# A change to a kernel

A Trainium2 kernel in raw Bass. Each change is traced through the code before it is run; then its result is given, and at the end why.

## The inputs

From the reference program:

~~~python
kernel_name = 'mk_adaln_d1_jaxref_r8_998096'
_drawn_inputs = setup_inputs
def setup_inputs(seed: int=0):
    np.random.seed(seed)
    _w = jnp.asarray
    def _L0_attn_setup():
        import jax, jax.numpy as jnp
        import numpy as np
        D_MODEL = 128
        NUM_HEADS = 16
        D_K = D_MODEL // NUM_HEADS
        ROPE_THETA = 10000.0
        def _apply_rope(t):
            S, dk = (t.shape[-2], t.shape[-1])
            inv_freq = 1.0 / ROPE_THETA ** (jnp.arange(0, dk, 2) / dk)
            angles = jnp.outer(jnp.arange(S), inv_freq)
            cos = jnp.repeat(jnp.cos(angles), 2, axis=-1).astype(t.dtype)
            sin = jnp.repeat(jnp.sin(angles), 2, axis=-1).astype(t.dtype)
            t_even = t[..., 0::2]
            t_odd = t[..., 1::2]
            t_rot = jnp.stack([-t_odd, t_even], axis=-1).reshape(t.shape)
            return t * cos + t_rot * sin
        key = jax.random.key(seed)
        kx, kq, kk, kv, ko = jax.random.split(key, 5)
        B, S = (4, 256)
        std = (2.0 / (D_MODEL + D_MODEL)) ** 0.5
        def w(k):
            return jax.random.truncated_normal(k, -3.0, 3.0, (D_MODEL, D_MODEL), jnp.float32) * std
        return {'x': jax.random.normal(kx, (B, S, D_MODEL), jnp.float32), 'Wq': w(kq), 'Wk': w(kk), 'Wv': w(kv), 'Wo': w(ko)}
    _L0_attn_in = _L0_attn_setup()
    def _L0_ffn_setup():
        import jax, jax.numpy as jnp
        import numpy as np
        import math
        N_EXP = 8
        TOP_K = 2
        CAPACITY_FACTOR = 1.25
        def _capacity(num_tokens):
            cap = math.floor(TOP_K * CAPACITY_FACTOR * num_tokens / N_EXP)
            cap += cap % 2
            return int(cap)
        key = jax.random.key(seed)
        k1, k2, k3, k4 = jax.random.split(key, 4)
        B, C, d = (4, 128, 128)
        x = jax.random.normal(k1, (B, C, d), dtype=jnp.float32)
        w_g = jax.random.normal(k2, (d, N_EXP), dtype=jnp.float32) * 0.02
        c_fc = jax.random.normal(k3, (N_EXP, d, 4 * d), dtype=jnp.float32) * 0.02
        c_proj = jax.random.normal(k4, (N_EXP, 4 * d, d), dtype=jnp.float32) * 0.02
        return {'x': x, 'w_g': w_g, 'c_fc': c_fc, 'c_proj': c_proj}
    _L0_ffn_in = _L0_ffn_setup()
    _L0_c = _w((lambda *s: np.random.randn(*s).astype(np.float32) * 0.05)(1, 128))
    _L0_wmod = _w((lambda *s: np.random.randn(*s).astype(np.float32) * 0.05)(128, 6 * 128) * 128 ** (-0.5))
    _d = {'L0_attn_x': _L0_attn_in['x'], 'L0_attn_Wq': _L0_attn_in['Wq'], 'L0_attn_Wk': _L0_attn_in['Wk'], 'L0_attn_Wv': _L0_attn_in['Wv'], 'L0_attn_Wo': _L0_attn_in['Wo'], 'L0_ffn_w_g': _L0_ffn_in['w_g'], 'L0_ffn_c_fc': _L0_ffn_in['c_fc'], 'L0_ffn_c_proj': _L0_ffn_in['c_proj'], 'L0_c': _L0_c, 'L0_wmod': _L0_wmod}
    _x0 = _d['L0_attn_x']
    _d['L0_attn_x'] = jax.random.normal(jax.random.fold_in(jax.random.key(seed), 1), (1, 2048, 128), dtype=_x0.dtype)
    del _x0
    return _d
def setup_inputs(seed=0):
    import zlib
    import numpy as np
    out = dict(_drawn_inputs(seed))
    spreads = {}
    factors = {'L0_attn_Wq': 2.929,
     'L0_attn_Wk': 2.835,
     'L0_ffn_w_g': 6.83,
     'L0_ffn_c_fc': 6.067,
     'L0_ffn_c_proj': 5.962}
    for name, (base, spread) in spreads.items():
        noise = np.random.default_rng([zlib.crc32(name.encode()), seed]).standard_normal(out[name].shape)
        drawn = base * np.exp(spread * noise) if base else spread * noise
        out[name] = jnp.asarray(drawn.astype(out[name].dtype))
    for name, factor in factors.items():
        out[name] = (out[name] * factor).astype(out[name].dtype)
    return out
~~~

## The kernel

This version passes the check below. Parts that the changes do not touch are left out, as marked.

~~~python
import numpy as np
import concourse.bass as bass
from concourse import mybir
from contextlib import ExitStack
P = 128
S = 2048
D = 128
H = 16
DK = D // H
NT = S // P
QB = 512
NB = S // QB
# ... lines 13 to 19 stand in the diff
F = 4 * D
NF = F // P
CAP = 2 * int(1.25 * S) // E
CT = CAP // P
NSLOT = E * CAP
ROW = D + 2
NOWHERE = 1e6
SCALE = float(DK) ** -0.5
EPS = 1e-5
TERMS = [(0, 0), (0, 1), (1, 0), (1, 1), (0, 2), (2, 0)]
ROWS = DK * len(TERMS)
KROWS = ROWS + 3
# ... lines 32 to 45 stand in the diff
            pieces.append(((0, 1), i, QB * b, keys))
# ... lines 47 to 79 stand in the diff
    EXTRA = {"xt": (0.44, 0.65), "q": (1.72, 1.2), "k": (1.72, 1.2), "v": (0.86, 0.5), "norm": (0.88, 1.0),
             "ot": (0.44, 0.5), "wo": (0.86, 2.7), "h2t": (0.44, 0.65), "logit": (1.0, 5.0), "rank": (0.6, 6.0),
             "negmax": (0.06, 0.25)}
    def __init__(self):
        self.plan = [("ln", 0), ("xt", 0), ("mod", 0), ("q", 0), ("k", 0), ("ln", 1), ("mod", 1)] + projections(1)[:4]
        self.plan += [("v", 0), ("v", 1)]
        self.pe = self.dve = self.act = self.pool = 0.0
# ... lines 87 to 93 stand in the diff
        self.unit = -1
    def switch(self, mode):
        return self.SWITCH if mode != self.mode else 0.0
    def issue(self, mode, at, busy):
        self.mode = mode
        self.pe = at + busy
        return self.pe + self.DRAIN + self.SEEN
    def d_start(self, mode, ready=0.0):
        return max(self.pe + self.switch(mode), self.d_free[self.nd % DW], ready)
    def a_start(self, banks, mode, ready=0.0):
# ... lines 104 to 109 left out
    def a_use(self, seen, pace, last):
        start = max(self.act, seen)
        self.act = start + pace
        self.a_free[self.na % AW] = start + last + 0.06
        self.na += 1
        return start + last
    def piece(self, u, n, at):
        pairs, i, k0, keys = max_pieces(u)[n]
        masked = k0 + keys == P * (i + 1)
        columns = len(pairs) * keys
        seen = self.issue(self.ROW, at, columns / 2400 + 0.004 * len(pairs) + 0.112 * masked * len(pairs))
        self.d_use(seen, 0.064 + columns / 480, 0.155 + columns / 480)
        self.plan.append(("max", u, n))
        if n == len(max_pieces(u)) - 1:
            self.plan.append(("maxend", u))
            self.dve += 0.3
# ... lines 126 to 153 stand in the diff
            return self.d_start(self.FULL, chain[0])
        if step[0] in A_KIND:
            return self.a_start(1, self.FULL, chain[0])
        return max(self.pe, chain[0])
    def chain_step(self, chain, at):
        step = chain[1].pop(0)
        kind = step[0]
        self.plan.append(step)
        end = at
        if kind in D_KIND:
            busy, use = self.EXTRA[kind]
            self.d_use(self.issue(self.FULL, at, busy), use, use)
            end = self.dve + (2.0 if kind == "wo" else 0.1)
        elif kind in A_KIND:
            busy, use = self.EXTRA[kind]
            end = self.a_use(self.issue(self.FULL, at, busy), use, use + 0.1) + 0.1
            if kind == "negmax":
                self.score_ready[step[1]] = end + FLIGHT
# ... lines 172 to 177 stand in the diff
            self.rows_in[step[1]] = end + 14.0
        chain[0] = end
        if not chain[1]:
# ... lines 181 to 197 stand in the diff
                t = len(self.exp_end)
                if u in self.score_ready and (t < PR or len(self.av_end) > (t - PR + 1) // GH):
                    at_score = self.a_start(2, self.ROW, self.score_ready[u])
                    if t >= PR:
                        at_score = max(at_score, self.av_end[(t - PR + 1) // GH] - 0.4)
            chain = min(self.chains, key=lambda c: (self.chain_start(c), c[0])) if self.chains else None
            at_chain = self.chain_start(chain) if chain else never
            at_av, end_av = never, never
# ... lines 206 to 211 stand in the diff
                raise ValueError("nothing can go on")
# ... lines 213 to 219 stand in the diff
            elif at_score <= near:
# ... lines 221 to 238 left out
            else:
                self.piece(*pieces.pop(0), at_max)
        for part in groups:
# ... lines 242 to 257 stand in the diff
                continue
            self.aring[s] = len(self.bank_use)
            if s[0] != "score":
# ... lines 261 to 271 stand in the diff
    st = Steps()
    plan, dring, aring = st.plan, st.dring, st.aring
# ... lines 274 to 278 left out
    with ctx:
        def sb(name, shape, dt=f32):
            return ctx.enter_context(nc.sbuf_tensor(name, shape, dt))
        def sem(name):
            return ctx.enter_context(nc.semaphore(name))
        X = sb("X", [P, NT, D])
        XN = sb("XN", [P, NT, ROW])
        hT = sb("hT", [P, S])
        KS = sb("KS", [P, NPAIR, S], bf16)
        QP = sb("QP", [P, NPAIR, 2, QB], bf16)
        VX = sb("VX", [P, NT, H, DK + 1])
        PRB = sb("PRB", [P, PR, QB])
# ... lines 291 to 294 left out
        OT = sb("OT", [P, NG, QB])
        RT = sb("RT", [P, 2, 3, QB])
# ... lines 297 to 307 left out
        half = sb("half", [P, NT])
# ... lines 309 to 311 left out
        mask_i = sb("mask_i", [P, 2, P], bf16)
        mask_c = sb("mask_c", [P, 2, P], bf16)
# ... lines 314 to 324 stand in the diff
        I8 = sb("I8", [P, MAXR, 8], u32)
# ... lines 326 to 335 left out
        row_id = sb("row_id", [P, TOPK, NT])
        row_u = sb("row_u", [P, TOPK, NT], u32)
        wt = sb("wt", [P, 3, MAXR])
        empty = sb("empty", [P, CT, ROW])[:, :, :]
        XK = sb("XK", [P, MAXR, ROW])
        On = sb("On", [P, TB, D])
        OnT = sb("OnT", [P, QB])
        flat = KS[:, :, :].rearrange("p a s -> p (a s)").bitcast(f32)
        XB = flat[:, 0:2 * CT * ROW].rearrange("p (n t d) -> p n t d", n=2, t=CT)
        XBT = flat[:, 3 * CAP:5 * CAP].rearrange("p (n s) -> p n s", n=2)
# ... lines 346 to 351 left out
        SC = [ctx.enter_context(nc.psum_tensor(f"score{i}", [P, QB], f32)) for i in range(3)]
        AV = ctx.enter_context(nc.psum_tensor("av", [P, QB], f32))
# ... lines 354 to 360 left out
        wg_in, zero_out, parts_zero = sem("wg_in"), sem("zero_out"), sem("parts_zero")
        k_first_put = sem("k_first_put")
# ... lines 363 to 369 stand in the diff
        dve_const = sem("dve_const")
        act_silu = sem("act_silu")
# ... lines 372 to 374 left out
        modt_ok, modb_ok = sem("modt_ok"), sem("modb_ok")
        d_full, d_free = [sem(f"d_full{i}") for i in range(DW)], [sem(f"d_free{i}") for i in range(DW)]
# ... lines 377 to 384 stand in the diff
        scattered, xk_ok = sem("scattered"), sem("xk_ok")
        xb_in = [sem(f"xb_in{i}") for i in range(2)]
# ... lines 387 to 394 left out
        def wait_full(eng, step):
            if step[0] in D_KIND:
                r = dring[step]
                eng.wait_ge(d_full[r % DW], 2 * (r // DW + 1))
                return WK[:, 2 * (r % DW):2 * (r % DW) + 2, :]
            r = aring[step]
            eng.wait_ge(a_full[r % AW], r // AW + 1)
            return SC[r % AW]
        def wait_read(eng, step):
            if step[0] in D_KIND:
                eng.wait_ge(d_free[dring[step] % DW], dring[step] // DW + 1)
            else:
                eng.wait_ge(a_read, st.areads[step])
        def wait_bank(eng, r):
            kind, count = st.bank_use[r]
            eng.wait_ge(exped if kind == "exp" else a_read, count)
        def slot_free(step):
# ... lines 412 to 417 stand in the diff
        def puts(b):
# ... lines 419 to 428 left out
        def _(sp):
# ... lines 430 to 450 left out
            def expand(b):
# ... lines 452 to 466 left out
                for n, pairs in enumerate((slice(0, NPAIR // 2), slice(NPAIR // 2, NPAIR))):
                    for par in range(2):
                        sp.dma_start(KS[64 * par:64 * par + ROWS, pairs, cols],
                                     k_pairs[par, :, pairs, cols]).then_inc((qk_got, qk_more)[n][b], 16)
                        if b < 2:
# ... lines 472 to 484 stand in the diff
                for par in range(2):
                    sp.dma_start(QP[64 * par:64 * par + ROWS, :, b % 2, :],
                                 q_pairs[par, :, :, QB * b:QB * (b + 1)]).then_inc(qk_got[b], 16)
            def load_w2(n):
                two = slice(2 * n, 2 * n + 2)
# ... lines 490 to 500 left out
            def swap_masks():
                sp.wait_ge(const_ok, 2)
                for half in range(2):
                    other = slice(64 * (1 - half), 64 * (1 - half) + 64)
                    for mask in (mask_i, mask_c):
                        sp.dma_start(mask[64 * half:64 * half + 64, 1, :], mask[other, 0, :]).then_inc(mask_in, 16)
# ... lines 507 to 515 stand in the diff
                    if s[1] == 0:
# ... lines 517 to 547 left out
        def _(pool):
            g = nc.gpsimd
            n = [0]
            def chain(ins):
                n[0] += 1
                ins.then_inc(pool_step, 1)
                pool.wait_ge(pool_step, n[0])
# ... lines 555 to 596 left out
            for s in plan:
# ... lines 598 to 612 left out
                elif s[0] == "split":
# ... lines 614 to 628 left out
                    else:
                        g.tensor_scalar(parts(i, b, 2), r, 1.0, 1.0, ALU.mult, ALU.mult).then_inc(parts_ok, 1)
# ... lines 631 to 642 stand in the diff
                    g.tensor_copy(nmp_r[2], by_head[2]).then_inc(nmp_ok, 1)
                    if u < E // 2:
                        pool.wait_ge(dve_const, 2)
                        for e in (2 * u, 2 * u + 1):
# ... lines 647 to 653 stand in the diff
                                        MODB[:, 1:2, :].to_broadcast([P, NF, D]), ALU.mult).then_inc(w2_ok, 1)
                        gates += 1
                elif s[0] == "h2":
                    b = s[1]
                    first, nt = BATCHES[b]
                    pool.wait_ge(stats2_ok, first + nt)
                    rstd_of(1, slice(first, first + nt))
                elif s[0] == "h2t":
                    b = s[1]
                    first, nt = BATCHES[b]
                    tiles = slice(first, first + nt)
                    own = slice(xk_tile(first), xk_tile(first) + nt)
                    if first >= MAXR:
                        pool.wait_ge(scattered, 16 * TOPK * MAXR)
                    pool.wait_ge(h2_ok, b + 1)
                    g.tensor_copy(XK[:, own, 0:D], XN[:, tiles, 0:D]).then_inc(xk_ok, 1)
                    g.tensor_copy(XK[:, own, D], row_id[:, 1, tiles]).then_inc(xk_ok, 1)
                elif s[0] == "scatter":
                    _, b, m = s
                    first, nt = ROUTES[b]
                    if m == 0:
                        pool.wait_ge(rows_ok, b + 1)
                        pool.wait_ge(zero_out, 16 * E)
                    if b >= 1 and m == 0:
                        pool.wait_ge(scattered, 16 * (TOPK * first))
                    k, t = 1 - m // nt, m % nt
                    row = XN[:, first + t, :] if k == 0 else XK[:, xk_tile(first + t), :]
                    g.indirect_dma_start(out=slots_x[:, :],
                                         out_offset=bass.IndirectOffsetOnAxis(
                                             ap=put_at[:, b % 2, k * nt + t:k * nt + t + 1], axis=0),
                                         in_=row, in_offset=None, bounds_check=NSLOT - 1,
                                         oob_is_err=False).then_inc(scattered, 16)
# ... lines 686 to 697 left out
        def _(act):
# ... lines 699 to 701 left out
            for s in plan:
# ... lines 703 to 732 left out
                elif s[0] == "v":
# ... lines 734 to 736 left out
                    a.activation(VX[:, TB * b:TB * (b + 1), :, 0:DK],
                                 w[:, 0:QB].rearrange("p (t h d) -> p t h d", t=TB, h=H),
                                 ACT.Copy).then_inc(a_read, 1)
# ... lines 740 to 771 stand in the diff
                        wait_full(act, ("wo", s[1] - 1))
                    wide = P * BATCHES[s[1]][1]
# ... lines 774 to 794 left out
        def _(dve):
            v = nc.vector
            n = [0]
            def chain(ins):
                n[0] += 1
                ins.then_inc(dve_step, 1)
                dve.wait_ge(dve_step, n[0])
            for s in plan:
# ... lines 803 to 853 left out
                elif kind in ("q", "k"):
# ... lines 855 to 867 left out
                    if i:
# ... lines 869 to 873 left out
                        if b == 0:
                            v.memset(AV[:, :], 0.0).then_inc(dve_const, 1)
                            chain(v.memset(empty, 0.0))
                            v.memset(empty[:, :, D:D + 1], NOWHERE).then_inc(dve_const, 1)
                elif kind == "max":
# ... lines 879 to 904 stand in the diff
                    strips = w.rearrange("p n (h r) -> p n h r", h=H)
                    if t == 0 and 1 <= b < NB:
                        wait_full(dve, ("ot", b - 1))
                    at = on_tile(b, t)
# ... lines 909 to 948 left out
                elif kind == "rank":
                    b = s[1]
                    first_tile, nt = ROUTES[b]
                    tiles = slice(first_tile, first_tile + nt)
                    own = slice(xk_tile(first_tile), xk_tile(first_tile) + nt)
                    w = wait_full(dve, s)[:, 0, :]
                    flat_n = E * TOPK * nt
                    local, total = w[:, 0:flat_n], w[:, flat_n:2 * flat_n]
                    fl, earlier, oh = incl_s[:, 0:flat_n], before_s[:, 0:flat_n], OH_s[:, 0:flat_n]
                    incl = fl.rearrange("p (e k t) -> p e k t", e=E, k=TOPK)
                    choice = oh.rearrange("p (e k t) -> p e k t", e=E, k=TOPK)
                    first = first_s[:, 0:E * nt].rearrange("p (e t) -> p e t", e=E)
# ... lines 961 to 1002 left out
                    dve.wait_ge(ediff_ok, b + 1)
                    dve.wait_ge(xk_ok, 2 * (b + NB - 1))
                    chain(v.tensor_scalar(wt[:, 2, 0:nt], wt[:, 1, 0:nt], 1.0, None, ALU.add))
                    chain(v.reciprocal(XN[:, tiles, D + 1], wt[:, 2, 0:nt]))
                    chain(v.tensor_tensor(XK[:, own, D + 1], XN[:, tiles, D + 1], wt[:, 1, 0:nt], ALU.mult))
                    dve.sem_inc(rows_ok, 1)
            for e in range(E + 1):
                if e < E:
                    dve.wait_ge(xbt_ps, e + 1)
# ... lines 1012 to 1046 left out
        def _(pe):
            t_ = nc.tensor
            def take(step):
                r = dring[step]
                if r >= DW:
                    pe.wait_ge(d_free[r % DW], r // DW)
                return WK[:, 2 * (r % DW):2 * (r % DW) + 2, :], d_full[r % DW]
# ... lines 1054 to 1059 left out
            for s in plan:
# ... lines 1061 to 1090 left out
                elif kind == "v":
# ... lines 1092 to 1096 left out
                        last = t_.matmul(w[:, t * P:(t + 1) * P], hT[:, (TB * b + t) * P:(TB * b + t + 1) * P],
                                         wsb[:, 2, :], start=True, stop=True)
# ... lines 1099 to 1110 stand in the diff
                        pe.wait_ge(mask_in, 16 * 4)
                    for n, a in enumerate(pairs):
                        done = n == len(pairs) - 1
                        for half in range(2):
                            rows = slice(64 * half, 64 * half + ROWS)
# ... lines 1116 to 1120 left out
                        for part in range(2 if ends else 0):
                            for half in range(2):
# ... lines 1123 to 1125 left out
                                if done and part == 1:
                                    last.then_inc(ok, 1)
                elif kind == "negmax":
# ... lines 1129 to 1193 stand in the diff
                            last = t_.transpose(w[:, n, g * P:(g + 1) * P], OT[:, g, q:q + P], ident[:, :])
                        last.then_inc(ok, 1)
                elif kind == "ot":
                    b = s[1]
                    w, ok = take_bank(s)
# ... lines 1199 to 1291 left out
def kernel(**inputs):
# ... lines 1293 to 1304 left out
    for name, a in arrays.items():
        args.append(nc.dram_tensor(name, a.shape, _mybir.dt.from_np(a.dtype), kind="ExternalInput").ap())
    args.append(nc.dram_tensor("out_dram", (1, S, D), _mybir.dt.float32, kind="ExternalOutput").ap())
# ... lines 1308 to 1310 left out
~~~

## The check

Each version is built for the chip and then run in the instruction-level simulator with its race detector on. The run must end, and the outputs must be finite and agree with the reference within bounds. A version can fail by a data race, a semaphore race, a deadlock, NaN or inf, wrong values, a read of memory that it has not written, or a refusal by the build. The simulator fills memory that was never written with NaN and refuses most reads of bytes that still belong to an earlier tile.

## Change 1, to the kernel above

~~~diff
--- before.py
+++ after.py
@@ -13,7 +13,6 @@
 TB = QB // P
 GH = 4
 NG = H // GH
-NU = NB * NG
 NPAIR = H // 2
 E = 8
 TOPK = 2
@@ -32,14 +31,20 @@
 DW = 2
 AW = 3
 PR = 16
-D_KIND = ("mod", "q", "k", "max", "norm", "wo", "logit", "rank", "tail")
+D_KIND = ("mod", "q", "k", "max", "norm", "wo", "logit", "rank")
 A_KIND = ("xt", "v", "negmax", "ot", "h2t", "score")
+QW = 256
+NC = S // QW
+UT = QW // P
+NU = NC * NG
+MB = 4
 def units():
-    return [(b, g) for b in range(NB) for g in range(NG)]
+    return [(c, g) for c in range(NC) for g in range(NG)]
 def max_pieces(u):
-    b, _ = units()[u]
+    c, _ = units()[u]
     pieces = []
-    for i in range(TB * b, TB * (b + 1)):
+    for i in range(UT * c, UT * (c + 1)):
+        b = i // TB
         pieces += [((a,), i, k0, QB) for k0 in range(0, QB * b, QB) for a in range(GH // 2)]
         keys = P * (i + 1) - QB * b
         if 2 * keys <= QB:
@@ -47,33 +52,28 @@
         else:
             pieces += [((a,), i, QB * b, keys) for a in range(GH // 2)]
     return pieces
-def first_column(u, kt):
-    return P * max(0, kt - TB * units()[u][0])
-AV_WIDE = 256
-def av_columns(u, kt):
-    q0 = first_column(u, kt)
-    return [(max(q0, lo), lo + AV_WIDE) for lo in range(0, QB, AV_WIDE) if q0 < lo + AV_WIDE]
-BATCHES = [(TB * b, TB) for b in range(NB - 1)] + [(TB * (NB - 1), TB // 2), (TB * (NB - 1) + TB // 2, TB // 2)]
-HALF = BATCHES[-1][0] - 1
+def on_diagonal(u, kp):
+    return kp == units()[u][0]
+def key_columns(u, kp):
+    return [(0, 0, QW), (QW, P, QW)] if on_diagonal(u, kp) else [(0, 0, QW), (QW, 0, QW)]
+def score_columns(u, kp):
+    at, lo, hi = key_columns(u, kp)[1]
+    return at + hi - lo
+BATCHES = [(TB * b, TB) for b in range(NB - 1)] + [(TB * (NB - 1), UT), (TB * (NB - 1) + UT, UT)]
+BATCH_AFTER = {2 * b + 1: b for b in range(NB - 1)} | {NC - 2: NB - 1, NC - 1: NB}
 ROUTES = [(0, TB * (NB - 1))] + BATCHES[NB - 1:]
 MAXR = ROUTES[0][1]
 def epilogue(b):
     steps = [("norm", b, t) for t in range(0, BATCHES[b][1], 2)] + [("ot", b), ("wo", b), ("h2", b), ("h2t", b)]
-    return steps + (routing(max(0, b - NB + 2)) if b >= NB - 2 else [])
+    return steps + (routing(b - NB + 2) if b >= NB - 2 else [])
 def routing(r):
     return [("logit", r), ("rank", r)] + [("scatter", r, m) for m in range(TOPK * ROUTES[r][1])]
-def last_epilogues():
-    one, two = epilogue(NB - 1), epilogue(NB)
-    order = [("ot", one), ("norm", two), ("wo", one), ("ot", two), ("h2", one), ("wo", two), ("h2t", one), ("h2", two),
-             ("logit", one), ("rank", one), ("h2t", two), ("logit", two), ("scatter", one), ("rank", two),
-             ("scatter", two)]
-    return [step for kind, steps in order for step in steps if step[0] == kind]
 def projections(b):
     steps = [("xn", b), ("xt", b), ("q", b), ("k", b)]
     if b >= 2:
         steps += [("split", b, n) for n in range(12)]
     return steps + [("v", b)]
-LAUNCH_AT = {2: 2, 3: 6}
+LAUNCH_AT = {2: 4, 3: 12}
 class Planner:
     ROW, COL, FULL = "row", "col", "full"
     SWITCH, DRAIN, SEEN = 0.1, 0.165, 0.095
@@ -87,7 +87,7 @@
         self.mode = self.ROW
         self.d_free, self.a_free = [0.0] * DW, [0.0] * AW
         self.nd = self.na = 0
-        self.exp_end, self.av_end = [], []
+        self.exp_end, self.av_end, self.evac_end = [], [], {-1: 0.0}
         self.score_ready = {}
         self.chains = []
         self.rows_in = {}
@@ -126,28 +126,33 @@
             self.pool = max(self.pool, self.dve + 0.1) + 1.5
             self.chains.append([self.pool + 0.1, [("negmax", u)]])
     def scores(self, u, kt, a, at):
-        wide = QB - first_column(u, kt)
-        seen = self.issue(self.ROW, at, wide / 2400 + 0.004 + 0.112 * (kt >= TB * units()[u][0]))
+        wide = score_columns(u, kt)
+        seen = self.issue(self.ROW, at, wide / 2400 + 0.008 + 0.112 * (not MASK_POOL and on_diagonal(u, kt)))
         for half in range(2):
-            self.exp_end.append(self.a_use(seen, 0.05 + wide / 1200, 0.17 + wide / 1200) + 0.06)
+            end = self.a_use(seen, 0.05 + wide / 1200, 0.17 + wide / 1200) + 0.06
+            if MASK_POOL and half and on_diagonal(u, kt):
+                self.pool = end = max(self.pool, end) + 1.0
+                self.exp_end[-1] = end
+            self.exp_end.append(end)
         self.plan.append(("score", u, kt, a))
     def av_time(self, part):
         u, kt, n = part
-        lo, hi = av_columns(u, kt)[n]
+        _, lo, hi = key_columns(u, kt)[n]
         return (hi - lo) / 600 - 0.02
     def avs(self, part, at):
         u, kt, n = part
         seen = self.issue(self.COL, at, self.av_time(part))
         self.plan.append(("av",) + part)
-        if n < len(av_columns(u, kt)) - 1:
+        if n == 0:
             return
         self.av_end.append(seen)
-        b, g = units()[u]
-        if kt == TB * (b + 1) - 1:
+        c, g = units()[u]
+        if kt == c:
             self.plan.append(("evac", u))
-            self.act = max(self.act, seen) + 0.5
-            if g == NG - 1:
-                self.chains.append([self.act + 0.2, epilogue(b)])
+            self.act = max(self.act, seen) + 0.27
+            self.evac_end[u] = self.act + 0.18
+            if g == NG - 1 and c in BATCH_AFTER:
+                self.chains.append([self.act + 0.2, epilogue(BATCH_AFTER[c])])
     def chain_start(self, chain):
         step = chain[1][0]
         if step[0] in D_KIND:
@@ -172,6 +177,9 @@
         elif kind in ("xn", "h2"):
             self.act = max(self.act, at) + 0.9
             end = self.act + 0.2
+        elif kind == "scatter":
+            self.pool = max(self.pool, at) + 1.3
+            end = self.pool + 1.0
         elif kind == "split":
             self.pool = max(self.pool, at) + 1.0
             end = self.pool
@@ -181,17 +189,16 @@
             self.chains.remove(chain)
     def run(self):
         pieces = [(u, n) for u in range(NU) for n in range(len(max_pieces(u)))]
-        scores = [(u, kt, a) for u in range(NU) for kt in range(TB * (units()[u][0] + 1)) for a in range(GH // 2)]
-        groups = [(u, kt, n) for u in range(NU) for kt in range(HALF + 1 if u == NU - 1 else TB * (units()[u][0] + 1))
-                  for n in range(len(av_columns(u, kt)))]
+        scores = [(u, kp, a) for u in range(NU) for kp in range(units()[u][0] + 1) for a in range(GH // 2)]
+        groups = [(u, kp, n) for u in range(NU) for kp in range(units()[u][0] + 1) for n in range(2)]
         while pieces or scores:
             if pieces and pieces[0][0] > self.unit:
                 self.unit = pieces[0][0]
                 self.chains += [[self.pe, projections(b)] for b, first in LAUNCH_AT.items() if first == self.unit]
             never = float("inf")
             at_max = self.d_start(self.ROW) if pieces else never
-            if pieces and pieces[0][1] == 0 and pieces[0][0] % NG == 0 and pieces[0][0] >= 2 * NG:
-                at_max = max(at_max, self.rows_in.get(pieces[0][0] // NG, never))
+            if pieces and pieces[0][1] == 0 and pieces[0][0] % (2 * NG) == 0 and pieces[0][0] >= 4 * NG:
+                at_max = max(at_max, self.rows_in.get(pieces[0][0] // (2 * NG), never))
             at_score = never
             if scores:
                 u, kt, a = scores[0]
@@ -206,6 +213,8 @@
             done = len(self.av_end)
             if groups and len(self.exp_end) >= GH * (done + 1):
                 at_av = max(self.pe + self.switch(self.COL), self.exp_end[GH * (done + 1) - 1])
+                if groups[0][1:] == (0, 0):
+                    at_av = max(at_av, self.evac_end[groups[0][0] - 1])
                 end_av = at_av + self.av_time(groups[0]) + self.SWITCH
             soon = min(at_max, at_score, at_chain, at_av)
             if soon == never:
@@ -213,7 +222,11 @@
             near = soon + NEAR
             if at_chain <= near and at_chain - chain[0] > AGE:
                 self.chain_step(chain, at_chain)
+            elif self.mode == self.COL and at_av <= near and groups[0][2] and end_av <= min(at_score, at_max) + JOIN:
+                self.avs(groups.pop(0), at_av)
             elif at_score <= near and self.act - at_score < CALM:
+                self.scores(*scores.pop(0), at_score)
+            elif at_score <= near and pieces and scores and pieces[0][0] - scores[0][0] > AHEAD:
                 self.scores(*scores.pop(0), at_score)
             elif at_max <= near and (self.dve - at_max < CALM or at_score > near):
                 self.piece(*pieces.pop(0), at_max)
@@ -242,16 +255,17 @@
             self.avs(part, self.pe)
         while self.chains:
             self.chain_step(self.chains[0], self.chain_start(self.chains[0]))
-        self.plan += [("evac", NU - 1), ("norm", NB - 1, 0), ("tail", 0)] + last_epilogues()
         return self.plan
-NEAR, CALM, LATE, LATE_D, HOLD = 0.15, 0.6, 0.1, 0.6, 0.5
-FLIGHT, AGE = 4.2, 1.5
-LOADS_FROM = 8
+NEAR, CALM, LATE, LATE_D, HOLD, JOIN = 0.02, 1.0, 0.0, 0.3, 0.8, -1.0
+FLIGHT, AGE = 4.2, 3.0
+MASK_POOL = True
+AHEAD = 1
+LOADS_FROM, GATES_FROM = 16, 23
 class Steps:
     def __init__(self):
         self.plan = Planner().run()
         self.dring = {s: n for n, s in enumerate(x for x in self.plan if x[0] in D_KIND)}
-        self.aring, self.areads, self.tile = {}, {}, {}
+        self.aring, self.areads, self.tile, self.diag = {}, {}, {}, {}
         self.bank_use = []
         for s in self.plan:
             if s[0] not in A_KIND:
@@ -261,11 +275,12 @@
                 self.areads[s] = len(self.areads) + 1
                 self.bank_use.append(("read", self.areads[s]))
                 continue
-            _, u, kt, a = s
+            _, u, kp, a = s
             for half in range(2):
-                j = 2 * a + half
-                self.tile[u, kt, j] = len(self.tile)
+                self.tile[u, kp, 2 * a + half] = len(self.tile)
                 self.bank_use.append(("exp", len(self.tile)))
+            if on_diagonal(u, kp):
+                self.diag[u, kp, a] = len(self.diag) + 1
 def block_kernel(nc, x, Wq, Wk, Wv, Wo, w_g, c_fc, c_proj, c, wmod, cos_t, sin_t, pad_t, out):
     f32, bf16, u32 = mybir.dt.float32, mybir.dt.bfloat16, mybir.dt.uint32
     ALU, ACT, AX = mybir.AluOpType, mybir.ActivationFunctionType, mybir.AxisListType
@@ -314,11 +329,11 @@
         identb = mask_i[:, 0, :]
         before = sb("before", [P, P])
         ones = sb("ones", [P, P])
-        mpart = sb("mpart", [P, 2, GH * TB, NB])
-        mx = sb("mx", [P, 2, GH * TB])
-        nm = sb("nm", [P, 2, 3, GH * TB])
-        nmp = sb("nmp", [P, 2, 2, GH // 2, 3, TB], bf16)
-        mrow = sb("mrow", [3 * GH * TB, 2, P], bf16)
+        mpart = sb("mpart", [P, MB, GH * UT, NB])
+        mx = sb("mx", [P, MB, GH * UT])
+        nm = sb("nm", [P, MB, 3, GH * UT])
+        nmp = sb("nmp", [P, MB, 2, GH // 2, 3, UT], bf16)
+        mrow = sb("mrow", [3 * GH * UT, MB, P], bf16)
         rl = sb("rl", [P, 2, H])
         LG = sb("LG", [P, MAXR, E])
         T8 = sb("T8", [P, MAXR, 8])
@@ -363,7 +378,7 @@
         qk_put = [sem(f"qk_put{b}") for b in range(NB)]
         qk_got = [sem(f"qk_got{b}") for b in range(NB)]
         qk_more = [sem(f"qk_more{b}") for b in range(NB)]
-        m_got = [sem(f"m_got{i}") for i in range(2)]
+        m_got = [sem(f"m_got{i}") for i in range(MB)]
         const_ok = sem("const_ok")
         pool_step = sem("pool_step")
         dve_step = sem("dve_step")
@@ -377,8 +392,8 @@
         a_full, a_read = [sem(f"a_full{i}") for i in range(AW)], sem("a_read")
         roped, parts_ok = sem("roped"), sem("parts_ok")
         mx_ok, nmp_ok, mrow_ok = sem("mx_ok"), sem("nmp_ok"), sem("mrow_ok")
-        exped, av_ok, evaced = (
-            sem(n) for n in ("exped", "av_ok", "evaced"))
+        exped, masked, av_ok, evaced = (
+            sem(n) for n in ("exped", "masked", "av_ok", "evaced"))
         stats2_ok, h2_ok = sem("stats2_ok"), sem("h2_ok")
         wo_ok, w2_ok = sem("wo_ok"), sem("w2_ok")
         diff_ok, ediff_ok, oh_ok, rows_ok = (sem(n) for n in ("diff_ok", "ediff_ok", "oh_ok", "rows_ok"))
@@ -412,6 +427,9 @@
             return d_free[dring[step] % DW]
         def xk_tile(t):
             return t % MAXR
+        def norm_of(c):
+            b = next(b for b, (first, nt) in enumerate(BATCHES) if first <= UT * c < first + nt)
+            return ("norm", b, UT * c - BATCHES[b][0])
         def on_tile(b, t):
             return (BATCHES[b][0] + t) % TB
         N_FIRST = sum(part == 0 for _, part in TERMS)
@@ -472,13 +490,14 @@
                             sp.dma_start(QP[64 * par:64 * par + ROWS, pairs, b, :],
                                          q_pairs[par, :, pairs, cols]).then_inc((qk_got, qk_more)[n][b], 16)
             def put_negmax(u):
-                b, g = units()[u]
+                c, g = units()[u]
                 sp.wait_ge(mrow_ok, u + 1)
+                at = QW * (c % 2)
                 for n in range(GH):
                     par, a = n // 2, n % 2
-                    sp.dma_start(QP[64 * par + ROWS:64 * par + KROWS, 2 * g + a, b % 2, :]
-                                 .rearrange("r (i q) -> r i q", i=TB),
-                                 mrow[3 * TB * n:3 * TB * (n + 1), u % 2, :]).then_inc(m_got[u % 2], 16)
+                    sp.dma_start(QP[64 * par + ROWS:64 * par + KROWS, 2 * g + a, c // 2 % 2, at:at + QW]
+                                 .rearrange("r (i q) -> r i q", i=UT),
+                                 mrow[3 * UT * n:3 * UT * (n + 1), u % MB, :]).then_inc(m_got[u % MB], 16)
             def reload_q(b, t):
                 sp.wait_ge(exped, t + 1)
                 sp.wait_ge(qk_put[b], 16 * puts(b))
@@ -507,9 +526,10 @@
             went = 0
             reload_after = {}
             for b in range(2, NB):
-                u = NG * (b - 1) - 1
-                last = ("score", u, TB * (b - 1) - 1, GH // 2 - 1)
-                reload_after[max(last, ("split", b, 11), key=plan.index)] = (b, st.tile[u, TB * (b - 1) - 1, GH - 1])
+                kp = 2 * (b - 1) - 1
+                u = NG * (kp + 1) - 1
+                last = ("score", u, kp, GH // 2 - 1)
+                reload_after[max(last, ("split", b, 11), key=plan.index)] = (b, st.tile[u, kp, GH - 1])
             for s in plan:
                 if s in (("k", 0), ("k", 1), ("split", 2, 11), ("split", 3, 11)):
                     expand(s[1])
@@ -631,12 +651,12 @@
                 elif s[0] == "maxend":
                     u = s[1]
                     pool.wait_ge(mx_ok, u + 1)
-                    if u >= 2:
-                        pool.wait_ge(mrow_ok, u - 1)
-                    nm_r = [nm[:, u % 2, r, :] for r in range(3)]
-                    nmp_r = [nmp[:, u % 2, :, :, r, :].rearrange("p n a i -> p a n i") for r in range(3)]
-                    by_head = [x.rearrange("p (a n i) -> p a n i", n=2, i=TB) for x in nm_r]
-                    chain(g.tensor_scalar(nm_r[0], mx[:, u % 2, :], -1.0, 1.0, ALU.mult, ALU.mult))
+                    if u >= MB:
+                        pool.wait_ge(mrow_ok, u - MB + 1)
+                    nm_r = [nm[:, u % MB, r, :] for r in range(3)]
+                    nmp_r = [nmp[:, u % MB, :, :, r, :].rearrange("p n a i -> p a n i") for r in range(3)]
+                    by_head = [x.rearrange("p (a n i) -> p a n i", n=2, i=UT) for x in nm_r]
+                    chain(g.tensor_scalar(nm_r[0], mx[:, u % MB, :], -1.0, 1.0, ALU.mult, ALU.mult))
                     for r in range(2):
                         chain(g.tensor_copy(nmp_r[r], by_head[r]))
                         chain(g.tensor_tensor(by_head[r + 1], by_head[r], nmp_r[r], ALU.subtract))
@@ -647,7 +667,16 @@
                             pool.dma_start(slots_x[e * CAP:(e + 1) * CAP, :].rearrange("(p t) d -> p t d", p=P),
                                            empty).then_inc(zero_out, 16)
                 elif s[0] == "score":
-                    if s[1] >= 2 * NG + 2 and gates < E:
+                    _, u, kp, a = s
+                    if on_diagonal(u, kp):
+                        t = st.tile[u, kp, 2 * a + 1]
+                        pool.wait_ge(exped, t + 1)
+                        for h in range(2):
+                            tile = PRB[:, (t - 1 + h) % PR, 0:2 * QW].rearrange("p (n q) -> p n q", n=2)[:, :, 0:P]
+                            last = g.affine_select(out=tile, in_=tile, compare_op=ALU.is_ge, fill=0.0, base=0,
+                                                   pattern=[[0, 2], [1, P]], channel_multiplier=-1)
+                        last.then_inc(masked, 1)
+                    elif u >= GATES_FROM and gates < E:
                         if gates == 0:
                             pool.wait_ge(w2_in, 16 * E // 2)
                         g.tensor_tensor(W2[:, gates], W2[:, gates],
@@ -740,32 +769,31 @@
                 elif s[0] == "negmax":
                     u = s[1]
                     w = wait_full(act, s)
-                    if u >= 2:
-                        act.wait_ge(m_got[u % 2], 16 * GH * (u // 2))
-                    a.activation(mrow[:, u % 2, :], w[0:3 * GH * TB, 0:P // 2].bitcast(bf16),
-                                 ACT.Copy).then_inc(a_read, 1)
+                    if u >= MB:
+                        act.wait_ge(m_got[u % MB], 16 * GH * (u // MB))
+                    a.activation(mrow[:, u % MB, :], w[0:3 * GH * UT, 0:P // 2].bitcast(bf16), ACT.Copy).then_inc(a_read, 1)
                     wait_read(act, s)
                     act.sem_inc(mrow_ok, 1)
                 elif s[0] == "score":
-                    _, u, kt, pair = s
-                    q0 = first_column(u, kt)
+                    _, u, kp, pair = s
+                    wide = score_columns(u, kp)
                     for half in range(2):
-                        t = st.tile[u, kt, 2 * pair + half]
+                        t = st.tile[u, kp, 2 * pair + half]
                         if t >= PR:
                             act.wait_ge(av_ok, (t - PR) // GH + 1)
                         if t == 0:
                             wait_full(act, ("mod", 1))
                         r = aring[s] + half
                         act.wait_ge(a_full[r % AW], r // AW + 1)
-                        a.activation(PRB[:, t % PR, q0:QB], SC[r % AW][:, q0:QB], ACT.Exp, scale=SCALE).then_inc(exped, 1)
+                        a.activation(PRB[:, t % PR, 0:wide], SC[r % AW][:, 0:wide], ACT.Exp, scale=SCALE).then_inc(exped, 1)
                 elif s[0] == "evac":
                     u = s[1]
-                    b, g = units()[u]
-                    before_unit = sum(TB * (bb + 1) for bb, _ in units()[:u])
-                    act.wait_ge(av_ok, before_unit + (HALF if u == NU - 1 else TB * (b + 1) - 1) + 1)
-                    if b >= 1:
-                        wait_full(act, ("norm", b - 1, TB - 2))
-                    a.activation(OT[:, g, :], AV[:, :], ACT.Copy).then_inc(evaced, 1)
+                    c, g = units()[u]
+                    act.wait_ge(av_ok, sum(cc + 1 for cc, _ in units()[:u + 1]))
+                    if c >= 2:
+                        wait_full(act, norm_of(c - 2))
+                    a.activation(OT[:, g, QW * (c % 2):QW * (c % 2) + QW], AV[:, QW * (u % 2):QW * (u % 2) + QW],
+                                 ACT.Copy).then_inc(evaced, 1)
                 elif s[0] == "ot":
                     w = wait_full(act, s)
                     if 1 <= s[1] < NB:
@@ -879,26 +907,21 @@
                     _, u, m = s
                     pairs, i, k0, keys = max_pieces(u)[m]
                     w = wait_full(dve, s)
-                    part = mpart[:, u % 2, :, k0 // QB].rearrange("p (a n i) -> p n a i", n=2, i=TB)
+                    part = mpart[:, u % MB, :, k0 // QB].rearrange("p (a n i) -> p n a i", n=2, i=UT)
                     if len(pairs) == 1:
-                        v.tensor_reduce(part[:, :, pairs[0], i % TB], w[:, :, 0:keys], AX.X,
+                        v.tensor_reduce(part[:, :, pairs[0], i % UT], w[:, :, 0:keys], AX.X,
                                         ALU.max).then_inc(slot_free(s), 1)
                     else:
-                        v.tensor_reduce(part[:, :, :, i % TB],
+                        v.tensor_reduce(part[:, :, :, i % UT],
                                         w[:, :, 0:2 * keys].rearrange("p n (a k) -> p n a k", k=keys),
                                         AX.X, ALU.max).then_inc(slot_free(s), 1)
                 elif kind == "maxend":
                     u = s[1]
                     wait_read(dve, ("max", u, len(max_pieces(u)) - 1))
-                    if u >= 2:
-                        dve.wait_ge(nmp_ok, u - 1)
-                    v.tensor_reduce(mx[:, u % 2, :], mpart[:, u % 2, :, 0:units()[u][0] + 1], AX.X,
+                    if u >= MB:
+                        dve.wait_ge(nmp_ok, u - MB + 1)
+                    v.tensor_reduce(mx[:, u % MB, :], mpart[:, u % MB, :, 0:units()[u][0] // 2 + 1], AX.X,
                                     ALU.max).then_inc(mx_ok, 1)
-                elif kind == "tail":
-                    w = wait_full(dve, s)[:, 0, :]
-                    dve.wait_ge(evaced, NU)
-                    second = OT[:, NG - 1, QB // 2:QB]
-                    v.tensor_tensor(second, second, w[:, QB // 2:QB], ALU.add).then_inc(slot_free(s), 1)
                 elif kind == "norm":
                     _, b, t = s
                     w = wait_full(dve, s)
@@ -1099,12 +1122,13 @@
                     last.then_inc(ok, 1)
                 elif kind == "max":
                     _, u, m = s
-                    b, g = units()[u]
+                    c, g = units()[u]
+                    b = c // 2
                     pairs, i, k0, keys = max_pieces(u)[m]
                     w, ok = take(s)
-                    if m == 0 and g == 0:
+                    if m == 0 and g == 0 and c % 2 == 0:
                         pe.wait_ge(qk_got[b], 16 * 4)
-                    if m == 0 and g == NG // 2:
+                    if m == 0 and g == NG // 2 and c % 2 == 0:
                         pe.wait_ge(qk_more[b], 16 * (4 if b < 2 else 2))
                     ends = k0 + keys == P * (i + 1)
                     if u == 0 and m == 0:
@@ -1129,65 +1153,48 @@
                     u = s[1]
                     w, ok = take_bank(s)
                     pe.wait_ge(nmp_ok, u + 1)
-                    t_.transpose(w[0:3 * GH * TB, 0:P // 2].bitcast(bf16),
-                                 nmp[:, u % 2].rearrange("p n a r i -> p (n a r i)"), identb).then_inc(ok, 1)
+                    t_.transpose(w[0:3 * GH * UT, 0:P // 2].bitcast(bf16),
+                                 nmp[:, u % MB].rearrange("p n a r i -> p (n a r i)"), identb).then_inc(ok, 1)
                 elif kind == "score":
-                    _, u, kt, a = s
-                    b, g = units()[u]
-                    q0 = first_column(u, kt)
-                    if u == 0 and kt == 0 and a == 0:
+                    _, u, kp, a = s
+                    c, g = units()[u]
+                    if u == 0 and kp == 0 and a == 0:
                         pe.wait_ge(ones_in, 32)
-                    if kt == 0 and a == 0:
-                        pe.wait_ge(m_got[u % 2], 16 * GH * (u // 2 + 1))
+                    if kp == 0 and a == 0:
+                        pe.wait_ge(m_got[u % MB], 16 * GH * (u // MB + 1))
                     banks = [take_bank(s, half) for half in range(2)]
-                    for half, (w, ok) in enumerate(banks):
-                        rows = slice(64 * half, 64 * half + KROWS)
-                        last = t_.matmul(w[:, q0:QB], KS[rows, 2 * g + a, kt * P:(kt + 1) * P],
-                                         QP[rows, 2 * g + a, b % 2, q0:QB], start=True, stop=kt < TB * b)
-                        if kt < TB * b:
-                            last.then_inc(ok, 1)
-                    for part in range(2 if kt >= TB * b else 0):
+                    for n, (at, lo, hi) in enumerate(key_columns(u, kp)):
+                        kt, q0 = 2 * kp + n, QW * (c % 2)
                         for half, (w, ok) in enumerate(banks):
-                            rows = slice(64 * half, 64 * half + 64)
-                            last = t_.matmul(w[:, q0:q0 + P], mask_c[rows, part, :], mask_i[rows, part, :],
-                                             start=False, stop=part == 1)
-                            if part == 1:
+                            rows = slice(64 * half, 64 * half + KROWS)
+                            last = t_.matmul(w[:, at:at + hi - lo], KS[rows, 2 * g + a, kt * P:(kt + 1) * P],
+                                             QP[rows, 2 * g + a, c // 2 % 2, q0 + lo:q0 + hi], start=True, stop=True)
+                            if n == 1:
                                 last.then_inc(ok, 1)
                 elif kind == "av":
-                    _, u, kt, n = s
-                    b, g = units()[u]
-                    lo, hi = av_columns(u, kt)[n]
-                    pe.wait_ge(exped, st.tile[u, kt, GH - 1] + 1)
-                    if u == 0 and kt == 0:
+                    _, u, kp, n = s
+                    c, g = units()[u]
+                    pe.wait_ge(exped, st.tile[u, kp, GH - 1] + 1)
+                    if on_diagonal(u, kp):
+                        pe.wait_ge(masked, st.diag[u, kp, GH // 2 - 1])
+                    if u == 0 and kp == 0 and n == 0:
                         pe.wait_ge(dve_const, 1)
-                    if g == 0 and kt == TB * b:
-                        wait_read(pe, ("v", b))
-                    if kt == 0 and u >= 1:
+                    if g == 0 and on_diagonal(u, kp):
+                        wait_read(pe, ("v", c // 2))
+                    if kp == 0 and n == 0 and u >= 1:
                         pe.wait_ge(evaced, u)
+                    at, lo, hi = key_columns(u, kp)[n]
+                    to = QW * (u % 2)
                     for j in range(GH):
-                        last = t_.matmul(AV[32 * j:32 * j + DK + 1, lo:hi], VX[:, kt, GH * g + j, :],
-                                         PRB[:, st.tile[u, kt, j] % PR, lo:hi], start=(kt == 0 and n == 0),
-                                         stop=(kt == (HALF if u == NU - 1 else TB * (b + 1) - 1)), skip_group_check=True)
-                    if hi == QB:
+                        last = t_.matmul(AV[32 * j:32 * j + DK + 1, to + lo:to + hi], VX[:, 2 * kp + n, GH * g + j, :],
+                                         PRB[:, st.tile[u, kp, j] % PR, at:at + hi - lo], start=(kp == 0 and n == 0),
+                                         stop=(kp == c and n == 1), skip_group_check=True)
+                    if n == 1:
                         last.then_inc(av_ok, 1)
-                elif kind == "tail":
-                    w, ok = take(s)
-                    w = w[:, 0, :]
-                    tail = range(HALF + 1, NT)
-                    pe.wait_ge(exped, len(st.tile))
-                    for kt in tail:
-                        q0 = first_column(NU - 1, kt)
-                        for j in range(GH):
-                            last = t_.matmul(w[32 * j:32 * j + DK + 1, q0:QB], VX[:, kt, H - GH + j, :],
-                                             PRB[:, st.tile[NU - 1, kt, j] % PR, q0:QB], start=(kt == tail[0]),
-                                             stop=(kt == tail[-1]))
-                    last.then_inc(ok, 2)
                 elif kind == "norm":
                     _, b, t = s
                     w, ok = take(s)
-                    pe.wait_ge(evaced, min(NG * (b + 1), NU))
-                    if b == NB:
-                        wait_read(pe, ("tail", 0))
+                    pe.wait_ge(evaced, NG * (BATCHES[b][0] + t + 2) // UT)
                     for n in range(2):
                         q = (BATCHES[b][0] + t + n) % TB * P
                         for g in range(NG):
~~~

### Trace

1. Hunks in order.
   - Constants: "tail" leaves `D_KIND`. `QW=256, NC=8, UT=2, NU=32, MB=4` enter.
   - `units`, `max_pieces` and `key_columns` go to 256-query units with paired key tiles. `BATCH_AFTER` is added, `last_epilogues` is removed and `LAUNCH_AT` doubles.
   - The Planner changes times for scores, avs, scatter and evac, plus its priority constants.
   - `Steps` adds `diag`.
   - `mpart, mx, nm, nmp, mrow` and `m_got` go to four slots. `masked` is added.
   - `put_negmax` and the reload points move. Pool gets `affine_select`.
   - ACT changes negmax, exp and evac. DVE changes max and maxend and loses tail. PE changes max, negmax, score, av and norm and loses tail.

2. Max pieces. For c=0, i=0,1 and b=0: keys are 128 and 256, both in the paired form. For c=7, i=14,15 and b=3: k0=0,512,1024 for each pair, then 384 or 512 keys per pair at k0=1536. `mpart` index k0//QB runs 0..3, and maxend reads `0:units()[u][0] // 2 + 1` = 0:4. At c=1 it reads 0:1, and pieces for i=2,3 write index 0. Every byte read is written. `i % UT` gives 0,1.

3. Negmax layout. nmp per unit is 2*2*3*2 = 24 columns, the transpose gives 24 rows, and mrow has 24 rows. For n=3 the DMA takes rows 18:24, six rows of 128, into `[3, 2, 128]`; r is outer and i inner on both sides. The destination `at` is 0 or 256 in buffer `c // 2 % 2`.

4. Four-slot reuse. Could DVE overwrite mx before Pool read it? At u=4 it waits nmp_ok ≥ 1, so unit 0 is done. Pool at u=4 waits mrow_ok ≥ 1, so transpose and copy of unit 0 are over before nmp[0] is rewritten. ACT at u=4 waits m_got[0] ≥ 64, the four DMAs of unit 0. PE at u=4 waits 128. One unit's puts alone are in flight per semaphore, so partial counts from two units cannot mix. At u=31 the values are 16*4*7=448 for ACT and 512 for PE.

5. Negmax rows in QP for u=16 overwrite those read by scores of c=0. PE issues those scores before transpose 16, and the Trainium skill's TensorE page states that matmuls complete in program order. The chain a_full → mrow_ok → SP orders the DMA. c=1 uses the other half.

6. Reload of Q. For b=2: kp=1, u=7, the last unit of c=1, which is the last user of buffer 0. For b=3: kp=3, u=15. Both match `c // 2 % 2`. The planner holds u=16 and u=24 on `rows_in`, and `pieces[0][0] - scores[0][0] > AHEAD` keeps scores close behind the maxima, so the last score of u=7 sits well before max 16.

7. Score columns. Off the diagonal: (0:256) and (256:512), one 2 KiB bank. On the diagonal: second matmul writes 256:384 with queries 128:256, and exp reads 0:384. Both have start=True. The second clears the bank's bits, but the PSUM page says bits and not data are cleared, and no later matmul adds there. Nothing unwritten is read.

8. Mask. Tile view `[:, :, 0:P]` gives columns 0:128 and 256:384. The value q − p ≥ 0 is kept, with p the key: diagonal block of tile 2c with queries 0:128, and of tile 2c+1 with queries 128:256. Columns 128:256 are tile 2c against later queries, all legal. SBUF only, so Pool may do it. `pool.wait_ge(exped, t + 1)` covers both halves. `last.then_inc(masked, 1)` covers two selects: each core finishes its share of the first before its share of the second, and completion needs all cores. The av waits diag of a=1, hence all four tiles.

9. Can exp of a still unmasked future key overflow? The maximum is causal. Logits after scale have spread near 8, with rows up to about 12. In row 0 a gap of some 50 to 60 is plausible, below 88. Later tiles have a high running maximum. The select replaces the entries by 0. This looks finite, though by estimate.

10. PRB ring. Four tiles per (u,kp), one av_ok per (u,kp) at n=1. At t=16, ACT waits av_ok ≥ 1. This agrees.

11. AV. Unit u uses half u%2 and starts at kp=0,n=0 with the full 256 columns; the c=0 diagonal n=1 adds to columns 128:256, bits set. Does start=True hurt the other half? Its group is stopped and `pe.wait_ge(evaced, u)` shows it evacuated, so no bank conflict with ACT either. Rows between heads come from the memset under dve_const. Evac waits: u=0 gives 1, u=4 gives 4+2=6. These match.

12. OT. c=2 waits norm_of(0)=("norm",0,0), c=3 ("norm",0,2), c=6 ("norm",2,0), c=7 ("norm",2,2). PE norm waits 4*(first+t+2)//2: 4, 8, ..., 28 for b=3, 32 for b=4. Each equals the evacs of its chunk. Norms start a chain right after c=1,3,5, well before the next chunk's evac.

13. Removed waits: those of tail guarded the second accumulator, which is gone. ("norm", 4) no longer needs it, since the plain evac holds the full sum.

14. Is Pool order safe between chains? h2t(3) waits `scattered, 16 * TOPK * MAXR` = 384, all 24 scatters of route 0, which are in chain epilogue(2). If the planner put h2t(3) before the last of them, Pool would hang. The model charges 2.3 µs per scatter, about 55 µs, after about 28 µs of norm to rank: last near 83 µs after c=5 ends. c=6 takes about 53 µs of exp, but max work on DVE is about 14 to 17 µs a unit plus about 16 µs of epilogue, so near 80 µs, with h2t(3) some 10 µs later. The margin is thin, and the choice lines of the planner are left out; a misorder is not shown.

15. rank(1) waits xk_ok 8 and rank(2) 10, matching h2t counts. Rank(2) rewriting put_at[0] follows rank(1)'s wait for xk_ok 8, so it follows h2t(3), which waited for route 0's scatters. scatter(2,0) waits 16*28.

16. Gates: non-diagonal scores from u=23 give 10 steps there alone, so all eight run; loads start at 16. Space: mrow grows 512 bytes, the other slots keep their size (mpart 4*8*4*4=512 as before).

17. Weighing: data, counts and shapes close. The riskiest new access is av reading tiles that Pool rewrites, closed by `pe.wait_ge(masked, st.diag[u, kp, GH // 2 - 1])`. The one open risk is a plan-order deadlock at h2t(3). The forecast is a pass.

Verdict before the run: it passes the check (chance of passing: 72 in 100).

### Result

The version deadlocked.

~~~text
DeadlockException: Deadlock detected!
simulate(): machine quiescent with 19 timeline(s) still parked — deadlock:
  core 0 I-1151: parked on SemWait { wait: SyncWait { sync_type: semaphore, id: 175, ant_name: Some("scattered"), wait_mode: sem_ge_imm, wait_value: Some(384), wait_reg: None }, receive_overhead_ns: 8 }
  core 0 I-3263: parked on SemWait { wait: SyncWait { sync_type: semaphore, id: 154, ant_name: Some("a_full0"), wait_mode: sem_ge_imm, wait_value: Some(185), wait_reg: None }, receive_overhead_ns: 4 }
  core 0 I-343: parked on SemWait { wait: SyncWait { sync_type: semaphore, id: 162, ant_name: Some("mrow_ok"), wait_mode: sem_ge_imm, wait_value: Some(31), wait_reg: None }, receive_overhead_ns: 0 }
  core 0 I-4513: parked on SemWait { wait: SyncWait { sync_type: semaphore, id: 150, ant_name: Some("d_full0"), wait_mode: sem_ge_imm, wait_value: Some(300), wait_reg: None }, receive_overhead_ns: 7 }
[cut]
~~~

## Trying a fix

Step 14 found this. `scattered` 384 on I-1151 is Pool at `h2t` of batch 3, ahead of route 0's last scatter; the `a_full0`, `mrow_ok` and `d_full0` waits are victims. The plan must put all of `epilogue(3)` behind the unfinished scatter chain.

~~~diff
--- before.py
+++ after.py
@@ -153,5 +153,9 @@
             self.evac_end[u] = self.act + 0.18
             if g == NG - 1 and c in BATCH_AFTER:
-                self.chains.append([self.act + 0.2, epilogue(BATCH_AFTER[c])])
+                routed = [chain for chain in self.chains if chain[1][-1][0] == "scatter"]
+                if routed:
+                    routed[-1][1] += epilogue(BATCH_AFTER[c])
+                else:
+                    self.chains.append([self.act + 0.2, epilogue(BATCH_AFTER[c])])
     def chain_start(self, chain):
         step = chain[1][0]
~~~

Only epilogues 2, 3 and 4 end in `scatter`, so earlier chains keep their places. Batch 3 now follows all 24 scatters of route 0 in every engine's order, and batch 4 follows batch 3. No later `evac` waits for a norm of batch 3 or 4: c=7 waits `("norm", 2, 2)`. No count or buffer changes. The remaining risk is a fault in the masking or the tail that the deadlock hid. Chance of passing: 80 in 100.

The patched version passed the check.

The run bears out the plan order as the fault: the check passes with all counts kept; the patched version was not run on a chip. The patch cures the deadlock but adds more order than needed. "must put all of `epilogue(3)` behind" is too strong: the first step of it that has to follow route 0's last scatter is `("h2t", 3)`. `("h2t", 4)` and `("scatter", 1, 0)` wait for the same 384, but they come after it. It gives up overlap of batch 3's norm, ot, wo and h2 with pending scatters. A test for `h2t` in `chain_start` could also hold it; that was not tried.

## Why change 1 failed

The rule comes from code and message: an in-order stream cannot wait for increments from its own later instructions. Pool issues the scatters as well as the wait, and chains are chosen by estimated start, with no dependency between them. Before the change, the last two epilogues were appended to the plan after `while self.chains` had drained, so every route-0 scatter already stood first. A chip would likewise hang (not run).

The trace in hindsight. Step 14 named the right wait and the right order, then let it go on an estimate. It charged 2.3 µs per scatter, the least possible, and skipped `at_chain - chain[0] > AGE` with `AGE = 3.0`. By that branch a ready chain step gets priority only after waiting over 3 µs, so a scatter can take above 5.3 µs and 24 of them about 127 µs, against 55 assumed. So thin a margin could not carry a pass.

Step 1 noted that `last_epilogues` is removed, but step 13 looked only at tail's waits, and no step asked which order the deleted line had fixed. `min(self.chains, key=lambda c: (self.chain_start(c), c[0]))` shows that nothing replaced it. The patched version restores an order by appending to the chain that still holds scatters.

Step 15 closed the `put_at` reuse with `h2t(3)`'s wait, which is the one that hung. Step 17 still called the hang the one open risk.

To carry over. When a change moves steps from a fixed tail into chains ordered by a cost model, find each wait on an engine for increments that the same engine issues, and require a line that fixes the plan order, or check the order in the plan that is built. The same holds for a ring of waits through several engines. A time estimate by hand is neither.
